# Tail of the kernel: moving the last sub-block's low-part split, its accumulation order and its output stores to other engines

A Trainium2 kernel in raw Bass, reviewed for correctness before it was run.

## The reference

~~~python
import numpy as np
import jax
import jax.numpy as jnp
def _softmax(x, axis=-1):
    return jax.nn.softmax(x, axis=axis)
def _gelu(x):
    return jax.nn.gelu(x, approximate=True)
def _silu(x):
    return jax.nn.silu(x)
def _sigmoid(x):
    return jax.nn.sigmoid(x)
def _layernorm(x, axis=-1, eps=1e-05):
    m = jnp.mean(x, axis=axis, keepdims=True)
    v = jnp.var(x, axis=axis, keepdims=True)
    return (x - m) / jnp.sqrt(v + eps)
def _scatter_add(tgt, idx, src, axis=0):
    return tgt.at[idx].add(src)
def _segment_sum(src, seg, n):
    return jax.ops.segment_sum(src, seg, n)
kernel_name = 'mk_flamingo_gated_d1_seqx_r4_4e4fe0'
def setup_inputs(seed: int=0):
    np.random.seed(seed)
    _w = jnp.asarray
    def _rec_inputs():
        import jax
        import jax.numpy as jnp
        _rk = jax.random.key(seed)
        x = 7.22e-05 + 1 * jax.random.normal(jax.random.fold_in(_rk, 1), (2, 1024, 256), jnp.float32)
        _lenS = 1024 - jax.random.randint(jax.random.fold_in(_rk, 7), (2,), 0, max(1, 1024 // 4) + 1, jnp.int32)
        _lenS2 = 64 - jax.random.randint(jax.random.fold_in(_rk, 8), (2,), 0, max(1, 64 // 4) + 1, jnp.int32)
        _ctx_768P = jax.random.normal(jax.random.fold_in(_rk, 11), (2, 16, 192), jnp.float32)
        _ctx_768c = jax.random.dirichlet(jax.random.fold_in(_rk, 511), 0.3 * jnp.ones((16,), jnp.float32), (2, 64))
        _ctx_768t = jnp.einsum('bsk,bkd->bsd', _ctx_768c, _ctx_768P)
        _ctx_768t = _ctx_768t * jax.lax.rsqrt(jnp.mean(jnp.square(_ctx_768t)) + 1e-12) * 0.953939
        ctx_768 = -0.000191848 + 0.999787 * (_ctx_768t + 0.3 * jax.random.normal(jax.random.fold_in(_rk, 611), (2, 64, 192), jnp.float32))
        _g = jax.random.normal(jax.random.fold_in(_rk, 9001), (2, 1), jnp.float32)
        _g = jnp.sign(_g) * jnp.maximum(jnp.abs(_g), 1.0) + (_g == 0) * 1.0
        g_xattn = _g[0]
        g_ffn = _g[1]
        return (x, ctx_768, g_xattn, g_ffn)
    x, ctx_768, g_xattn, g_ffn = _rec_inputs()
    def _L0_xattn_setup():
        import jax, jax.numpy as jnp
        import numpy as np
        DIM = 256
        CTX_DIM = 192
        H = 16
        DH = 64
        INNER = H * DH
        EPS = 1e-05
        def layer_norm(x, gamma, beta):
            mu = jnp.mean(x, axis=-1, keepdims=True)
            var = jnp.mean(jnp.square(x - mu), axis=-1, keepdims=True)
            return (x - mu) * jax.lax.rsqrt(var + EPS) * gamma + beta
        key = jax.random.key(seed)
        ks = jax.random.split(key, 8)
        B, N, M = (4, 512, 512)
        x = jax.random.normal(ks[0], (B, N, DIM), dtype=jnp.float32)
        context = jax.random.normal(ks[1], (B, M, CTX_DIM), dtype=jnp.float32)
        g_x = jnp.ones((DIM,), jnp.float32)
        b_x = jnp.zeros((DIM,), jnp.float32)
        g_c = jnp.ones((CTX_DIM,), jnp.float32)
        b_c = jnp.zeros((CTX_DIM,), jnp.float32)
        Wq = jax.random.normal(ks[2], (DIM, INNER), dtype=jnp.float32) / np.sqrt(DIM)
        Wk = jax.random.normal(ks[3], (CTX_DIM, INNER), dtype=jnp.float32) / np.sqrt(CTX_DIM)
        Wv = jax.random.normal(ks[4], (CTX_DIM, INNER), dtype=jnp.float32) / np.sqrt(CTX_DIM)
        Wo = jax.random.normal(ks[5], (INNER, DIM), dtype=jnp.float32) / np.sqrt(INNER)
        return {'x': x, 'context': context, 'g_x': g_x, 'b_x': b_x, 'g_c': g_c, 'b_c': b_c, 'Wq': Wq, 'Wk': Wk, 'Wv': Wv, 'Wo': Wo}
    _L0_xattn_all = _L0_xattn_setup()
    _L0_xattn_in = {k: v for k, v in _L0_xattn_all.items() if k in ('g_x', 'b_x', 'g_c', 'b_c', 'Wq', 'Wk', 'Wv', 'Wo')}
    del _L0_xattn_all
    def _L0_ffn_setup():
        import jax, jax.numpy as jnp
        import numpy as np
        TOP_K = 2
        def gelu(x):
            return jax.nn.gelu(x, approximate=False)
        key = jax.random.key(seed)
        ks = jax.random.split(key, 6)
        B, L, D, H, E, S = (4, 512, 256, 512, 8, 2)
        sd = 0.02
        return {'x': jax.random.normal(ks[0], (B, L, D), dtype=jnp.float32), 'router_w': jax.random.normal(ks[1], (D, E), dtype=jnp.float32) * sd, 'router_b': jnp.zeros((E,), dtype=jnp.float32), 'w1': jax.random.normal(ks[2], (E, D, H), dtype=jnp.float32) * sd, 'b1': jnp.zeros((E, H), dtype=jnp.float32), 'w2': jax.random.normal(ks[3], (E, H, D), dtype=jnp.float32) * sd, 'b2': jnp.zeros((E, D), dtype=jnp.float32), 'sw1': jax.random.normal(ks[4], (S, D, H), dtype=jnp.float32) * sd, 'sb1': jnp.zeros((S, H), dtype=jnp.float32), 'sw2': jax.random.normal(ks[5], (S, H, D), dtype=jnp.float32) * sd, 'sb2': jnp.zeros((S, D), dtype=jnp.float32)}
    _L0_ffn_all = _L0_ffn_setup()
    _L0_ffn_in = {k: v for k, v in _L0_ffn_all.items() if k in ('router_w', 'router_b', 'w1', 'b1', 'w2', 'b2', 'sw1', 'sb1', 'sw2', 'sb2')}
    del _L0_ffn_all
    return {'x': x, 'ctx_768': ctx_768, 'g_xattn': g_xattn, 'g_ffn': g_ffn, 'L0_xattn_g_x': _L0_xattn_in['g_x'], 'L0_xattn_b_x': _L0_xattn_in['b_x'], 'L0_xattn_g_c': _L0_xattn_in['g_c'], 'L0_xattn_b_c': _L0_xattn_in['b_c'], 'L0_xattn_Wq': _L0_xattn_in['Wq'], 'L0_xattn_Wk': _L0_xattn_in['Wk'], 'L0_xattn_Wv': _L0_xattn_in['Wv'], 'L0_xattn_Wo': _L0_xattn_in['Wo'], 'L0_ffn_router_w': _L0_ffn_in['router_w'], 'L0_ffn_router_b': _L0_ffn_in['router_b'], 'L0_ffn_w1': _L0_ffn_in['w1'], 'L0_ffn_b1': _L0_ffn_in['b1'], 'L0_ffn_w2': _L0_ffn_in['w2'], 'L0_ffn_b2': _L0_ffn_in['b2'], 'L0_ffn_sw1': _L0_ffn_in['sw1'], 'L0_ffn_sb1': _L0_ffn_in['sb1'], 'L0_ffn_sw2': _L0_ffn_in['sw2'], 'L0_ffn_sb2': _L0_ffn_in['sb2']}
def reference(x, ctx_768, g_xattn, g_ffn, L0_xattn_g_x, L0_xattn_b_x, L0_xattn_g_c, L0_xattn_b_c, L0_xattn_Wq, L0_xattn_Wk, L0_xattn_Wv, L0_xattn_Wo, L0_ffn_router_w, L0_ffn_router_b, L0_ffn_w1, L0_ffn_b1, L0_ffn_w2, L0_ffn_b2, L0_ffn_sw1, L0_ffn_sb1, L0_ffn_sw2, L0_ffn_sb2):
    import jax
    import jax.numpy as jnp
    def _L0_xattn_ref(x, context, g_x, b_x, g_c, b_c, Wq, Wk, Wv, Wo):
        import jax, jax.numpy as jnp
        import numpy as np
        DIM = 256
        CTX_DIM = 192
        H = 16
        DH = 64
        INNER = H * DH
        EPS = 1e-05
        def layer_norm(x, gamma, beta):
            mu = jnp.mean(x, axis=-1, keepdims=True)
            var = jnp.mean(jnp.square(x - mu), axis=-1, keepdims=True)
            return (x - mu) * jax.lax.rsqrt(var + EPS) * gamma + beta
        B, N, _ = x.shape
        M = context.shape[1]
        xn = layer_norm(x, g_x, b_x)
        cn = layer_norm(context, g_c, b_c)
        q = (xn @ Wq).reshape(B, N, H, DH).transpose(0, 2, 1, 3)
        k = (cn @ Wk).reshape(B, M, H, DH).transpose(0, 2, 1, 3)
        v = (cn @ Wv).reshape(B, M, H, DH).transpose(0, 2, 1, 3)
        scale = jnp.float32(1.0 / np.sqrt(DH))
        sim = jnp.einsum('bhid,bhjd->bhij', q, k) * scale
        attn = jax.nn.softmax(sim, axis=-1)
        out = jnp.einsum('bhij,bhjd->bhid', attn, v)
        out = out.transpose(0, 2, 1, 3).reshape(B, N, INNER)
        return out @ Wo
    def _L0_ffn_ref(x, router_w, router_b, w1, b1, w2, b2, sw1, sb1, sw2, sb2):
        import jax, jax.numpy as jnp
        import numpy as np
        TOP_K = 2
        def gelu(x):
            return jax.nn.gelu(x, approximate=False)
        B, L, D = x.shape
        E = router_b.shape[0]
        S = sw1.shape[0]
        xf = x.reshape(-1, D)
        sh = gelu(jnp.einsum('nd,sdh->snh', xf, sw1) + sb1[:, None, :])
        shared_out = (jnp.einsum('snh,shd->nd', sh, sw2) + sb2.sum(0)) / S
        gates = xf @ router_w + router_b
        topv, topi = jax.lax.top_k(gates, TOP_K)
        probs = jax.nn.softmax(topv, axis=-1)
        comb = jnp.einsum('nke,nk->ne', jax.nn.one_hot(topi, E, dtype=xf.dtype), probs)
        h = gelu(jnp.einsum('nd,edh->enh', xf, w1) + b1[:, None, :])
        y = jnp.einsum('enh,ehd->end', h, w2) + b2[:, None, :]
        moe_out = jnp.einsum('ne,end->nd', comb, y)
        return (shared_out + moe_out).reshape(B, L, D)
    x = x + jnp.tanh(g_xattn[0]) * _L0_xattn_ref(_layernorm(x, axis=-1), ctx_768, L0_xattn_g_x, L0_xattn_b_x, L0_xattn_g_c, L0_xattn_b_c, L0_xattn_Wq, L0_xattn_Wk, L0_xattn_Wv, L0_xattn_Wo)
    x = x + jnp.tanh(g_ffn[0]) * _L0_ffn_ref(_layernorm(x, axis=-1), L0_ffn_router_w, L0_ffn_router_b, L0_ffn_w1, L0_ffn_b1, L0_ffn_w2, L0_ffn_b2, L0_ffn_sw1, L0_ffn_sb1, L0_ffn_sw2, L0_ffn_sb2)
    return x
_drawn_inputs = setup_inputs
def setup_inputs(seed=0):
    import zlib
    import numpy as np
    out = dict(_drawn_inputs(seed))
    spreads = {'L0_xattn_g_x': (1.0, 0.2),
     'L0_xattn_b_x': (0.0, 0.496),
     'L0_xattn_g_c': (1.0, 0.2),
     'L0_xattn_b_c': (0.0, 0.1),
     'L0_ffn_router_b': (0.0, 0.1),
     'L0_ffn_b1': (0.0, 0.529),
     'L0_ffn_b2': (0.0, 0.1),
     'L0_ffn_sb1': (0.0, 0.498),
     'L0_ffn_sb2': (0.0, 0.1)}
    factors = {}
    for name, (base, spread) in spreads.items():
        noise = np.random.default_rng([zlib.crc32(name.encode()), seed]).standard_normal(out[name].shape)
        drawn = base * np.exp(spread * noise) if base else spread * noise
        out[name] = jnp.asarray(drawn.astype(out[name].dtype))
    for name, factor in factors.items():
        out[name] = (out[name] * factor).astype(out[name].dtype)
    return out
~~~

## The kernel before

This version passed the check below.

Parts that the change does not touch are left out, as marked.

~~~python
import numpy as np
import concourse.bass as bass
from concourse import mybir
from contextlib import ExitStack
F32 = mybir.dt.float32
F32R = mybir.dt.float32r
I32 = mybir.dt.int32
U32 = mybir.dt.uint32
ALU = mybir.AluOpType
ACT = mybir.ActivationFunctionType
AX = mybir.AxisListType
P = 128
BATCH, SEQ, D = 2, 1024, 256
TOK = BATCH * SEQ
NT = TOK // P
TPB = SEQ // P
KD = D // P
H, DH, CTX, CDIM = 16, 64, 64, 192
NPAIR = H // 2
HJ = H * CTX
KC, CK = 2, CDIM // 2
E, S, HID = 8, 2, 512
HC = HID // P
SHC = S * HC
TOPK = 2
SLOT_TILES = TOK * TOPK // P + E - 1
SLOTS = SLOT_TILES * P
SUB = 256
TPS = SUB // P
NSUB = TOK // SUB
EARLY = 6
PAIRS = SHC // 2
BANK = 512
INNER = H * DH
EPS = 1e-5
SCALE = 1.0 / np.sqrt(DH)
BIAS_ROWS = E + S
GROUPS = ((0, 4), (4, 8), (8, NT))
RANK_TILES = NT // 2
RANKED = (slice(0, RANK_TILES), slice(RANK_TILES, NT))
LEAD = 4
GROUP_OUT = 4
NAME_TILES = (E - 1) * NT + SLOT_TILES
NAME = 3
IN_FLIGHT = 4
COPIES = 3
GAP = 32
def build(nc, x, ctx, g_xattn, g_ffn, g_x, b_x, g_c, b_c, Wq, Wk, Wv, Wo,
          router_w, router_b, w1, b1, w2, b2, sw1, sb1, sw2, sb2, out):
    st = ExitStack()
    with st:
        def sb(name, shape, dt=F32):
            return st.enter_context(nc.sbuf_tensor(name, shape, dt))
        def sem(name):
            return st.enter_context(nc.semaphore(name))
        psum = st.enter_context(nc.psum_tensor("psum", [P, 8 * BANK], F32))
        bank = [psum[:, i * BANK:(i + 1) * BANK] for i in range(8)]
        y_rows = nc.dram_tensor("y_rows", [TOK, D], F32, kind="Internal").ap()
        names = nc.dram_tensor("names", [NAME_TILES * P, NAME], F32, kind="Internal").ap()
        y_tok = nc.dram_tensor("y_tok", [TOPK * TOK + NAME_TILES * P, D], F32, kind="Internal").ap()
        HT_WORDS, W_WORDS, SW_WORDS = SHC * SUB, E * HC * D, S * KD * HID
        AT_X = 0
        AT_COLS = AT_X + NT * D
        AT_Y = AT_COLS + 2 * KD * SUB
        AT_YT = AT_Y + 2 * KC * INNER
        AT_W = AT_YT + KD * TOK
        AT_SW = AT_W + 2 * W_WORDS
        AT_STEP = AT_SW + 4 * SW_WORDS
        AT_W2 = AT_STEP + 2 * SUB * 2 + 2 * HT_WORDS
        END = AT_W2 + W_WORDS
        AT_W2_HI = AT_YT + EARLY * KD * SUB - W_WORDS
        assert AT_W2_HI >= AT_COLS
        ALIGN = 32
# ... lines 74 to 83 left out
        A_WORDS = BATCH * KD * HJ
        A = split("A", [P, BATCH, KD, HJ], AT_W, AT_W + A_WORDS)
        VW = split("VW", [P, BATCH, NPAIR, D], AT_W + 2 * A_WORDS, AT_W + 3 * A_WORDS)
# ... lines 87 to 115 left out
        NVEC, NCVEC = SHC + 2 * KD + E * HC, 2 * KC
        PADT, PADE = RANK_TILES // 2, E // 2
# ... lines 118 to 147 left out
        SUB_WORDS = 2 * KD * SUB + 4 * SUB + 2 * HT_WORDS
# ... lines 149 to 157 left out
        PAIR_WORDS = 2 * SUB
# ... lines 159 to 187 left out
        NX, NQ = 4, 2
# ... lines 189 to 245 left out
        STEPS = range(-LEAD, NT + 3)
        LOOP0, LOOP1 = LEAD, NT - LEAD
        ROWS_FIRST = (NT - 2, NT - 1, NT)
        TOGETHER = 4
        WQ_BANK, K_BANKS, VEC_BANK = 1, (5, 6), 7
        WQ_DVE, WQ_ACT = (0, 1), (2, 3)
        WARM, WARM_MORE = 16, 10
        FOLD_BANK, FOLDS = 1, 8
        FOLD_HALVES = (range(0, FOLDS // 2), range(FOLDS // 2, FOLDS))
        V_BANKS = (6, 7)
        VW_BANKS = (4, 5, 0, 1, 6, 7, 2, 3)
        VW_AHEAD, VW_FIRST = 2, 4
        VW_ORDER = ((0, 0), (0, 2), (1, 0), (1, 2), (0, 4), (0, 6), (1, 4), (1, 6))
# ... lines 259 to 270 left out
        SW_PIECES = LOOP1 - LOOP0
        SW_PIECE = 2 * SW_WORDS // SW_PIECES
        SPLIT = 2
# ... lines 274 to 278 left out
        LATER = (0, 1)
        NAMED_FIRST, NAMED_PACE, NAMED_FROM = 4, 2, 4
        DELAY = 3
        HALVES = (range(0, PAIRS // 2), range(PAIRS // 2, PAIRS))
        FIRST_PARTS = (range(0, 1), range(1, 4), range(4, 5), range(5, 7), range(7, 2 * PAIRS))
# ... lines 284 to 287 left out
        UNROLL = 8
# ... lines 289 to 304 left out
        LAST = NSUB - 1
        assert LAST == EARLY + 1
        ACC, LAST_ACC = 6, 2
        GROUPS_OUT = (3, 0, 1, 2)
# ... lines 309 to 314 left out
        def _(sp):
# ... lines 316 to 320 left out
            n = NT // NX
            sp.dma_start(xs_all[:, 0:n, :], x_rows[:, 0:n, :]).then_inc(ld_x[0], 16)
            sp.dma_start(wv_sb[0:CK], Wv.rearrange("(k p) n -> p k n", p=CK)).then_inc(ld_v, 16)
            for i in range(1, NX):
                sp.dma_start(xs_all[:, i * n:(i + 1) * n, :], x_rows[:, i * n:(i + 1) * n, :]).then_inc(ld_x[i], 16)
            sp.dma_start(wo_sb[:, :, :], Wo.rearrange("(c p) n -> p c n", p=P)).then_inc(ld_o, 16)
            sp.dma_start(sw_raw[:, 0:SW_WORDS].rearrange("p (s k n) -> p s k n", s=S, k=KD),
# ... lines 328 to 360 left out
                row = sp.snap(regs[n], min_val=0, max_val=NAME_TILES - 1)
                sp.dma_start(table[:, s, :], name_tiles[at(row)].rearrange("a p c -> p (a c)")
                             ).then_inc(table_loaded[n], 16)
            sp.wait_ge(ye_psum, SLOT_TILES)
            sp.wait_ge(y_stored[0], 16 * ((SLOT_TILES + 1) // 2))
            sp.wait_ge(y_stored[1], 16 * (SLOT_TILES // 2))
            for g in GROUPS_OUT:
                for i in range(TOPK):
                    sp.dma_start(y_got[i][:, group(g), :], y_tiles[i][:, group(g), :]).then_inc(got[g], 16)
            def store_late(c):
                for t in range(c * TPS, (c + 1) * TPS):
                    sp.wait_ge(out_ready, t - EARLY * TPS + 1)
                    sp.dma_start(out_rows[:, t, :], xs_all[:, t, :]).then_inc(out_stored, 16)
            for n, g in enumerate(GROUPS_OUT[1:]):
                sp.wait_ge(summed, n + 2)
                sp.dma_start(out_rows[:, group(g), :], xs_all[:, group(g), :]).then_inc(out_stored, 16)
                if n == 0:
                    store_late(EARLY)
            store_late(LAST)
            sp.wait_ge(out_stored, 16 * (len(GROUPS_OUT) - 1 + NT - EARLY * TPS))
        @block.gpsimd
        def _(pool):
            nc.gpsimd.memset(minus_half[:, :], -0.5).then_inc(consts_a, 1)
            nc.gpsimd.memset(eps_col[:, :], EPS).then_inc(consts_a, 1)
            nc.gpsimd.memset(ones[:, :], 1.0).then_inc(consts_a, 1)
            pool.wait_ge(consts_a, 3)
            nc.gpsimd.affine_select(out=ident[:, :], in_=ones[:, :], compare_op=ALU.is_equal, fill=0.0, base=0,
                                    pattern=[[-1, P]], channel_multiplier=1).then_inc(consts, 1)
            nc.gpsimd.affine_select(out=before[:, :], in_=ones[:, :], compare_op=ALU.is_gt, fill=0.0, base=0,
                                    pattern=[[1, P]], channel_multiplier=-1).then_inc(consts, 1)
            nc.gpsimd.memset(kbd[:, :, :, :], 0.0).then_inc(kv_zeroed, 1)
            pool.wait_ge(cmv_ready, 1)
            nc.gpsimd.tensor_scalar(vec[:, :], mvc[:, 1:2], EPS, None, ALU.add).then_inc(cve_ready, 1)
            pool.wait_ge(cve_ready, 1)
            nc.gpsimd.tensor_tensor(rc[:, :], vec[:, :], minus_half[:, 0:1], ALU.pow).then_inc(crc_ready, 1)
            nc.gpsimd.iota(iota_e_i[:, :], [[1, E]], base=0, channel_multiplier=0).then_inc(counters, 1)
            nc.gpsimd.iota(iota_tile_i[:, :], [[P, NT]], base=0, channel_multiplier=0).then_inc(counters, 1)
# ... lines 398 to 434 left out
            twice(0)
            def step(i, par, has, fixed, turn=False):
                q = 1 - par
                def scale_rows():
# ... lines 439 to 465 left out
                def split_columns():
                    if has(i + 3):
                        pool.wait_ge(xn_hi_ready, i + 4)
                        nc.gpsimd.tensor_tensor(xn_lo[:, q, :, :], xn_raw[:, q, :, :], xn_hi[:, q, :, :].bitcast(F32),
                                                ALU.subtract).then_inc(xn_ready, 1)
                if fixed == 0:
                    split_columns()
# ... lines 473 to 480 left out
                if fixed is None:
                    piece = bass.ds((i - LOOP0) * SW_PIECE, SW_PIECE)
                    pool.wait_ge(sw_hi_ready, i - (LOOP0 - 1))
                    nc.gpsimd.tensor_tensor(sw_s[1][:, piece], sw_raw[:, piece], sw_s[0][:, piece].bitcast(F32),
                                            ALU.subtract).then_inc(sw_ready, 1)
            cols_h, cols_l = early[0]
            def columns_rest(c):
                pool.wait_ge(cols_hi, c + 1)
                nc.gpsimd.tensor_tensor(cols_l[:, :, :, :], yT[:, c * TPS:(c + 1) * TPS, :, :],
                                        cols_h[:, :, :, :].bitcast(F32), ALU.subtract).then_inc(cols_ready, 1)
            turns = [(n, k, t) for n in range(len(RANKED)) for k in range(TOPK) for t in range(NT)[RANKED[n]]]
            def name(first, end):
# ... lines 493 to 502 left out
            for n in range(NAMED_FIRST, len(turns), NAMED_PACE):
                pool.wait_ge(sh_hi, NAMED_FROM + (n - NAMED_FIRST) // NAMED_PACE)
                name(n, n + NAMED_PACE)
            def gather(s):
                pool.wait_ge(table_loaded[s % IN_FLIGHT], 16 * (s // IN_FLIGHT + 1))
                if s == 0:
                    pool.wait_ge(sh_lo, (EARLY - 1) * PAIRS + 1)
                    pool.wait_ge(first_pair_used, 1)
                if s >= 2:
                    pool.wait_ge(xt_psum, s - 1)
                nc.gpsimd.indirect_dma_start(xsl[:, s % 2, :], None, y_rows,
                                             bass.IndirectOffsetOnAxis(ap=table[:, s, 0:1].bitcast(I32), axis=0)
                                             ).then_inc(xsl_loaded[s % 2], 16)
            def scatter(s):
                pool.wait_ge(ye_ready, s + 1)
                nc.gpsimd.indirect_dma_start(y_tok, bass.IndirectOffsetOnAxis(ap=table[:, s, 1:2].bitcast(I32), axis=0),
                                             ysl[:, s % 2, :], None).then_inc(y_stored[s % 2], 16)
            for kept in y_kept:
                pool.wait_ge(kept, 16 * NT // 2)
            gather(0)
            gather(1)
            for s in range(SLOT_TILES):
                if s + 2 < SLOT_TILES:
                    gather(s + 2)
                if s >= 3:
                    scatter(s - 3)
            for s in range(SLOT_TILES - 3, SLOT_TILES):
                scatter(s)
        @block.scalar
        def _(act):
            for n, v in enumerate((g_c, b_c)):
                act.dma_start(cvec_rows[n * KC:(n + 1) * KC, :], v.rearrange("(k p) -> k p", p=CK)).then_inc(ld_cvec, 16)
            act.wait_ge(consts_a, 1)
            nc.scalar.activation(warm[:, :], minus_half[:, 0:1], ACT.Exp)
            at_row = 0
            for v, n in ((sb1.rearrange("s (m p) -> (s m) p", p=P), SHC), (g_x.rearrange("(k p) -> k p", p=P), KD),
                         (b_x.rearrange("(k p) -> k p", p=P), KD), (b1.rearrange("e (m p) -> (e m) p", p=P), E * HC)):
                act.dma_start(vec_rows[at_row:at_row + n, :], v).then_inc(ld_small, 16)
                at_row += n
            act.wait_ge(cvec_psum, 1)
            act.wait_ge(cnt_psum, 1)
            nc.scalar.activation(cvec_col[:, :], bank[0][0:CK, 2 * P:2 * P + NCVEC], ACT.Copy).then_inc(cvec_ready, 1)
            act.wait_ge(cvec_ready, 1)
            for k in range(KC):
                nc.scalar.activation(cnT[0:CK, k, :], bank[0][0:CK, k * P:(k + 1) * P], ACT.Identity,
                                     bias=bc_col[:, k:k + 1], scale=gc_col[:, k:k + 1]).then_inc(cnt_ready, 1)
            def blocks(dst, n, src, scale):
                act.wait_ge(kv_psum, n + 1)
                g = n % 2
                src = src[:, :].rearrange("p (c b j) -> p c b j", c=NPAIR // 2, b=BATCH)
                for a in range(2):
                    rows = slice(a * DH, (a + 1) * DH)
                    nc.scalar.activation(dst[rows, g * 4:(g + 1) * 4, :, a * CTX:(a + 1) * CTX], src[rows],
                                         ACT.Copy, scale=float(scale)).then_inc(kv_ready, 1)
# ... lines 557 to 585 left out
            def gates():
                act.wait_ge(ld_gate, 32)
                nc.scalar.activation(tg[:, :], gate[:, :], ACT.Tanh).then_inc(tg_ready, 1)
            def step(i, par, has, fixed, turn=False):
                q = 1 - par
                def exponentials():
# ... lines 592 to 637 left out
                if fixed is None:
                    act.wait_ge(ld_sw, 32)
                    piece = bass.ds((i - LOOP0) * SW_PIECE, SW_PIECE)
                    nc.scalar.activation(sw_s[0][:, piece], sw_raw[:, piece], ACT.Copy).then_inc(sw_hi_ready, 1)
            def columns(c, buffers):
                nc.scalar.activation(buffers[0][0][:, :, :, :], yT[:, bass.ds(c * TPS, TPS), :, :], ACT.Copy
                                     ).then_inc(cols_hi, 1)
# ... lines 645 to 649 left out
            def w2_copy(e):
# ... lines 651 to 654 left out
                nc.scalar.activation(w2_s[0][:, e, :, :], w2_raw[:, e, :, :], ACT.Copy).then_inc(w2_hi_ready, 1)
            def activations(j, buffers):
                _, stage, _ = buffers
                for u in range(2):
                    last = nc.scalar.activation(stage[:, j % 2, u, :], bank[2 + j][:, u * SUB:(u + 1) * SUB], ACT.Gelu,
                                                bias=sb1_col[:, 2 * j + u:2 * j + u + 1])
                last.then_inc(sh_raw, 1)
            def activations_kept(c, j, buffers):
                _, stage, (hT_h, _) = buffers
                act.wait_ge(sh_raw, c * PAIRS + (j + 1))
                nc.scalar.activation(hT_h[:, 2 * j:2 * j + 2, :], stage[:, j % 2, :, :], ACT.Copy).then_inc(sh_hi, 1)
            def shared(c, buffers, pairs=range(PAIRS), copies=(), ahead=None):
                for j in pairs:
                    act.wait_ge(sh_psum, c * PAIRS + (j + 1))
                    if j == PAIRS - 1 and ahead:
                        ahead()
                    if not (peeled(c) and (c in (0, LAST) and j < 2)):
                        act.wait_ge(sh_lo, c * PAIRS + (j - 1))
                    activations(j, buffers)
                    activations_kept(c, j, buffers)
# ... lines 675 to 719 left out
            def step(s, par, u):
# ... lines 721 to 728 left out
                act.wait_ge(b1_ready, s + 1)
                if not peeled(s) or s >= 1:
                    act.wait_ge(ht_lo, s)
                for m in range(HC):
                    last = nc.scalar.activation(hr[:, m, :], bank[4 + par][:, m * P:(m + 1) * P], ACT.Gelu,
                                                bias=b1_cur[:, par, m:m + 1])
                last.then_inc(ht_raw, 1)
                act.wait_ge(ht_raw, s + 1)
                nc.scalar.activation(hr_hi[:, par, :, :], hr[:, :, :], ACT.Copy).then_inc(ht_hi, 1)
            act.wait_ge(sh_lo, (EARLY - 1) * PAIRS + 2)
            turned(0, 0)
            w2_copy(0)
            routed(act, step)
            output(SLOT_TILES - 2, SLOT_TILES % 2)
            columns(LAST, final)
            output(SLOT_TILES - 1, (SLOT_TILES - 1) % 2)
            shared(EARLY, late)
            shared(LAST, final)
        @block.tensor
        def _(pe):
            pe.wait_ge(consts, 2)
            def warm(times):
                for n in range(times):
                    nc.tensor.transpose(bank[VEC_BANK][:, 0:P], ident[:, :], ident[:, :])
            warm(WARM)
            def context():
                pe.wait_ge(ld_cvec, 32)
                nc.tensor.transpose(bank[0][0:CK, 2 * P:2 * P + NCVEC], cvec_rows[:, :], ident[0:NCVEC, 0:NCVEC]
                                    ).then_inc(cvec_psum, 1)
                pe.wait_ge(cn_ready, 1)
                for k in range(KC):
                    last = nc.tensor.transpose(bank[0][0:CK, k * P:(k + 1) * P], cn[:, k * CK:(k + 1) * CK], ident[:, :])
                last.then_inc(cnt_psum, 1)
            def heads(w, g, out):
                for u in range(4):
                    c = g * 4 + u
                    for k in range(KC):
# ... lines 766 to 806 left out
            def values():
# ... lines 808 to 822 left out
                pe.wait_ge(ld_b2, (2 + 2 * COPIES) * 16)
            def step(i, par, has, fixed, turn=False):
                q = 1 - par
                def weights():
# ... lines 827 to 909 left out
                if has(i):
# ... lines 911 to 915 left out
                    if fixed == 1 or not has(i + 2):
                        output(((pt_lo, VW[0]),), False, True).then_inc(o_psum, 1)
                if fixed == NT:
                    hidden_first(4)
# ... lines 920 to 925 left out
                if has(i) and has(i + 2) and fixed != 1:
                    output(((pt_lo, VW[0]),), False, True).then_inc(o_psum, 1)
                if fixed == NT:
                    project_first(1, range(1))
                    project_first_rest(0, range(1))
            def hidden(c, buffers, pairs=range(PAIRS), parts=None):
                (cols_h, cols_l), _, _ = buffers
                pe.wait_ge(cols_ready, c + 1)
# ... lines 934 to 954 left out
            def later_biases(c):
                pe.wait_ge(cur_ready, turn_of(c) + 1)
                for t in range(TPS):
                    last = nc.tensor.matmul(bank[1][:, t * D:(t + 1) * D], bias_w[:, 1, t * P:(t + 1) * P],
                                            bias_rows[:, :], start=True, stop=True)
                last.then_inc(bias_psum, 1)
            def projection(buffers, acc):
                _, _, (hT_h, hT_l) = buffers
                def products(j, h_part, w_parts, start=False, stop=False, tiles=range(TPS)):
                    for t in tiles:
                        for m in (2 * j, 2 * j + 1):
                            for w_part in w_parts:
                                last = nc.tensor.matmul(bank[acc + t][:, 0:D], h_part[:, m, t * P:(t + 1) * P],
                                                        w_part[:, m, :],
                                                        start=start and m == 2 * j and w_part is w_parts[0],
                                                        stop=stop and m == 2 * j + 1)
                        if stop:
                            last.then_inc(acc_psum, 1)
                    return last
                def add_bias(turn, slot):
                    pe.wait_ge(cur_ready, turn_of(turn) + 1)
                    for t in range(TPS):
                        nc.tensor.matmul(bank[acc + t][:, 0:D], bias_w[:, slot, t * P:(t + 1) * P], bias_rows[:, :],
                                         start=False, stop=False)
                return products, hT_h, hT_l, add_bias
            def project(c, buffers, with_bias=True, with_later=False, acc=ACC, bias=None, ahead=None):
                products, hT_h, hT_l, add_bias = projection(buffers, acc)
                turn, slot = bias or (c, 0)
                if acc == ACC:
                    pe.wait_ge(acc_free, c * TPS + TPS)
                for j in range(PAIRS):
                    if j == PAIRS - 1 and ahead:
                        ahead()
                    pe.wait_ge(sh_hi, c * PAIRS + (j + 1))
                    products(j, hT_h, sw2_s, start=(j == 0))
                    if j == 1 and with_bias:
                        add_bias(turn, slot)
                        if with_later:
                            later_biases(c)
                    if j >= 1:
                        pe.wait_ge(sh_lo, c * PAIRS + j)
                        products(j - 1, hT_l, sw2_s[0:1])
                pe.wait_ge(sh_lo, c * PAIRS + PAIRS)
                products(PAIRS - 1, hT_l, sw2_s[0:1], stop=True)
            def fold_all():
                fold(0)
                fold(1)
            COUNTS = RANK_TILES * E
            def count_choices(n, ahead, totals):
                pe.wait_ge(chosen_ready, n + 1)
                group = chosen[:, RANKED[n], :].rearrange("p t e -> p (t e)")
                nc.tensor.matmul(ahead, before[:, :], group, start=True, stop=True)
                nc.tensor.matmul(totals, ones[:, :], group, start=True, stop=True).then_inc(count_psum, 1)
            def first_counts():
                pe.wait_ge(sub_ready, NT - 1)
                count_choices(0, bank[3][:, 0:COUNTS], bank[3][:, COUNTS:2 * COUNTS])
            def hidden_first(n):
                if n == 0:
                    pe.wait_ge(sw_ready, SW_PIECES)
                if n == 1:
                    pe.wait_ge(rank_read, 1)
                hidden(0, early, parts=[(w // 2, range(w % 2, w % 2 + 1)) for w in FIRST_PARTS[n]])
            def project_first(j, tiles):
                pe.wait_ge(sh_hi, j + 1)
                products(j, hT_h, sw2_s, start=(j == 0), tiles=tiles)
            def project_first_rest(j, tiles):
                pe.wait_ge(sh_lo, j + 1)
                products(j, hT_l, sw2_s[0:1], tiles=tiles)
            products, hT_h, hT_l, _ = projection(early, ACC)
# ... lines 1024 to 1029 left out
            for j in range(2, PAIRS):
                pe.wait_ge(sh_lo, j + 1)
                products(j, hT_l, sw2_s[0:1], stop=(j == PAIRS - 1))
            count_choices(1, bank[0][:, 0:COUNTS], bank[1][:, 0:COUNTS])
            hidden(1, early)
            project(1, early, with_bias=False)
            def shared_step(c, buffers, with_later=False):
                hidden(c, buffers, range(1, 2) if with_later else HALVES[0])
                bias_columns(c, 2 if with_later else 1)
# ... lines 1039 to 1065 left out
            def last_hi(j):
                pe.wait_ge(sh_hi, last_early * PAIRS + (j + 1))
                return products(j, hT_h, sw2_s, start=(j == 0))
            def last_lo(j):
                pe.wait_ge(sh_lo, last_early * PAIRS + (j + 1))
                products(j, hT_l, sw2_s[0:1], stop=(j == PAIRS - 1))
            def last_early_sub():
# ... lines 1073 to 1114 left out
                for m in range(HC):
                    last = nc.tensor.transpose(bank[4 + par][:, m * P:(m + 1) * P], hs[:, m * P:(m + 1) * P], ident[:, :])
                last.then_inc(ht_psum, 1)
            expert, fetch = experts(pe)
            fetch(0, 0)
            last_early_sub()
            pe.wait_ge(w1_ready, E)
            pe.wait_ge(sh_raw, EARLY * PAIRS)
            routed(pe, step)
            give(SLOT_TILES - 2, SLOT_TILES % 2, SLOT_TILES - 2)
            hidden(EARLY, late, range(0, 1))
            give(SLOT_TILES - 1, (SLOT_TILES - 1) % 2, SLOT_TILES - 1)
            hidden(EARLY, late, range(1, PAIRS))
            bias_columns(EARLY, 2)
            hidden(LAST, final)
            pe.wait_ge(ye_ready, SLOT_TILES)
            project(EARLY, late)
            pe.wait_ge(sh_raw, LAST * PAIRS + TPS)
            project(LAST, final, acc=LAST_ACC, bias=(EARLY, 1))
        @block.vector
        def _(dve):
            dve.sem_inc(acc_free, 2)
            nc.vector.memset(b2_rows[:, :], 0.0).then_inc(rows_zeroed, 1)
            dve.wait_ge(ld_ctx, 16)
            nc.vector.bn_stats(stc[:, :], ctx_sb[:, :]).then_inc(cst_ready, 1)
            dve.wait_ge(cst_ready, 1)
            nc.vector.bn_aggr(mvc[:, :], stc[:, :]).then_inc(cmv_ready, 1)
            dve.wait_ge(crc_ready, 1)
            nc.vector.tensor_scalar(cn[:, :], ctx_sb[:, :], mvc[:, 0:1], rc[:, 0:1], ALU.subtract, ALU.mult
                                    ).then_inc(cn_ready, 1)
            TABLES = 10
            def rank_tables():
                for r in (*run_t[0], *run_t[1], *run_e):
                    nc.vector.memset(r[:, :, :] if len(r.shape) == 3 else r[:, :], 0.0).then_inc(tables_ready, 1)
                dve.wait_ge(counters, 4)
                nc.vector.tensor_copy(iota_e[:, :], iota_e_i[:, :]).then_inc(tables_ready, 1)
                nc.vector.tensor_copy(iota_tile[:, :], iota_tile_i[:, :]).then_inc(tables_ready, 1)
# ... lines 1152 to 1155 left out
            def statistics(first, end):
                for t in range(first, end):
                    if t % (NT // NX) == 0:
                        dve.wait_ge(ld_x[t // (NT // NX)], 16)
                    nc.vector.bn_stats(st1[:, t, :], xs_all[:, t, :]).then_inc(st1_ready, 1)
            def moments(first, end):
                for t in range(first, end):
# ... lines 1163 to 1170 left out
            def fold_rest(half):
                for n in FOLD_HALVES[half]:
# ... lines 1173 to 1176 left out
                    nc.vector.tensor_tensor(part[1], bank[FOLD_BANK + n % 4].rearrange("p (c b n) -> p c b n", c=2, b=BATCH),
                                            part[0].bitcast(F32), ALU.subtract).then_inc(fold_lo, 1)
            def fold_and_statistics():
                fold_rest(1)
                statistics(*GROUPS[1])
                moments(*GROUPS[1])
            def values_rest(pieces):
                for n in pieces:
# ... lines 1185 to 1187 left out
                    nc.vector.tensor_tensor(VW[1][:, b, c:c + 2, :], bank[VW_BANKS[n]].rearrange("p (c n) -> p c n", c=2),
                                            VW[0][:, b, c:c + 2, :].bitcast(F32), ALU.subtract).then_inc(vw_lo, 1)
            def small_things():
                dve.wait_ge(ld_b2, (2 + 2 * COPIES) * 16)
# ... lines 1192 to 1197 left out
            def alone():
                dve.wait_ge(consts, 2)
            def step(i, par, has, fixed, turn=False):
                q = 1 - par
                scores = psum[:, (2 + 2 * par) * BANK:(4 + 2 * par) * BANK].rearrange("p (h j) -> p h j", h=H)
# ... lines 1203 to 1224 left out
                if has(i + 4):
# ... lines 1226 to 1232 left out
                    nc.vector.tensor_scalar(zbuf[:, par, :], xs_all[:, at(t), :].rearrange("p a d -> p (a d)"),
                                            mv1[:, at(t), 0:1].rearrange("p a d -> p (a d)"), r1[:, at(t)],
                                            ALU.subtract, ALU.mult).then_inc(z_ready, 1)
                if fixed == -2:
                    statistics(*GROUPS[2])
# ... lines 1238 to 1245 left out
                if has(i):
                    dve.wait_ge(pt_psum, i * 2 + 2)
                    dve.wait_ge(pt_hi_ready, i + 1)
                    nc.vector.tensor_tensor(pt_lo[:, :, :], psum[:, 6 * BANK:8 * BANK].rearrange("p (c n) -> p c n", c=NPAIR),
                                            pt_hi[:, :, :].bitcast(F32), ALU.subtract).then_inc(pt_lo_ready, 1)
                if turn or fixed in ROWS_FIRST:
                    rows()
# ... lines 1253 to 1279 left out
                if has(i + 2):
# ... lines 1281 to 1283 left out
                    nc.vector.tensor_tensor(Eb[par][:, :, :], scores, mx[:, par, :].unsqueeze(2).broadcast_to([P, H, CTX]),
                                            ALU.subtract).then_inc(sub_ready, 1)
                if has(i - 2):
                    alone()
# ... lines 1288 to 1292 left out
            def link(ins):
                count[0] += 1
                ins.then_inc(route, 1)
                dve.wait_ge(route, count[0])
            def columns_rest(c, buffers):
                cols_h, cols_l = buffers[0]
                dve.wait_ge(cols_hi, c + 1)
                nc.vector.tensor_tensor(cols_l[:, :, :, :], yT[:, bass.ds(c * TPS, TPS), :, :],
                                        cols_h[:, :, :, :].bitcast(F32), ALU.subtract).then_inc(cols_ready, 1)
            def hidden_rest(c, j, buffers):
                _, stage, (hT_h, hT_l) = buffers
                dve.wait_ge(sh_hi, c * PAIRS + (j + 1))
                pair = slice(2 * j, 2 * j + 2)
                nc.vector.tensor_tensor(hT_l[:, pair, :], stage[:, j % 2, :, :], hT_h[:, pair, :].bitcast(F32),
                                        ALU.subtract).then_inc(sh_lo, 1)
            def choose(n):
                g = RANKED[n]
                if n == 0:
                    dve.wait_ge(tables_ready, TABLES)
                dve.wait_ge(top_kept, 2 * (n + 1) * RANK_TILES)
                nc.vector.tensor_tensor(dif[:, g], val[:, g, 1], val[:, g, 0], ALU.subtract).then_inc(dif_ready, 1)
                for k in range(TOPK):
                    link(nc.vector.tensor_tensor(oh[:, k, g, :], iota_e[:, :].unsqueeze(1).broadcast_to([P, RANK_TILES, E]),
                                                 idx[:, g, k].unsqueeze(2).broadcast_to([P, RANK_TILES, E]), ALU.is_equal))
                nc.vector.tensor_tensor(chosen[:, g, :], oh[:, 0, g, :], oh[:, 1, g, :], ALU.add).then_inc(chosen_ready, 1)
            def weigh(n):
# ... lines 1319 to 1325 left out
                nc.vector.tensor_scalar(named[:, :, g, 2], prob[:, :, g], tg[:, 1:2], None, ALU.mult
                                        ).then_inc(weights_kept, 1)
            def read_counts(n, ahead, totals):
                g = RANKED[n]
                ahead, totals = (v.rearrange("p (t e) -> p t e", t=RANK_TILES) for v in (ahead, totals))
# ... lines 1331 to 1333 left out
                nc.vector.tensor_copy(run_t[n][0][:, PADT:, :], totals).then_inc(runs_ready, 1)
                nc.vector.tensor_tensor(place[:, g, :], ahead, tot[:, g, :], ALU.subtract).then_inc(rank_read, 1)
            def rank(n):
                g = RANKED[n]
# ... lines 1338 to 1355 left out
            COUNTS = RANK_TILES * E
# ... lines 1357 to 1369 left out
            def bias_split(c, steps=1):
# ... lines 1371 to 1374 left out
                part = bias_w[GAP:2 * GAP, 0:steps, :]
                nc.vector.tensor_tensor(part, src[GAP:2 * GAP], part.bitcast(F32), ALU.subtract).then_inc(cur_ready, 1)
            def add_shared(c, t, done):
                dve.wait_ge(acc_psum, c * TPS + (t + 1))
# ... lines 1379 to 1435 left out
            def w2_rest(e):
                dve.wait_ge(w2_hi_ready, W2_SPLIT.index(e) + 1)
                nc.vector.tensor_tensor(w2_s[1][:, e, :, :], w2_raw[:, e, :, :], w2_s[0][:, e, :, :].bitcast(F32),
                                        ALU.subtract).then_inc(w2_ready, 1)
            def w1_rest(e):
                dve.wait_ge(w1_hi_ready, e + 1)
                nc.vector.tensor_tensor(w1_s[1][:, e, :, :], w1_raw[:, e, :, :], w1_s[0][:, e, :, :].bitcast(F32),
                                        ALU.subtract).then_inc(w1_ready, 1)
            def hidden_rests(c, buffers, with_later=False, rests=(), ahead=None):
                for j in range(PAIRS):
                    hidden_rest(c, j, buffers)
# ... lines 1447 to 1452 left out
                if with_later:
                    add_later(c)
            def rests(c):
                return ([lambda e=e: w1_rest(e) for e in W1_LO.get(c, ())]
                        + [lambda e=e: w2_rest(e) for e in W2_LO.get(c, ())])
# ... lines 1458 to 1468 left out
            def turned(s, par):
                dve.wait_ge(xt_hi, s + 1)
                nc.vector.tensor_tensor(xsT_lo[:, :, :], bank[par][:, 0:D].rearrange("p (k n) -> p k n", k=KD),
                                        xsT_hi[:, :, :].bitcast(F32), ALU.subtract).then_inc(xt_lo, 1)
            def hidden_left(s, par):
                dve.wait_ge(ht_hi, s + 1)
# ... lines 1475 to 1496 left out
            w2_rest(7)
            routed(dve, step, {1: lambda: w2_rest(0), 2: late_start})
            hidden_left(SLOT_TILES - 1, (SLOT_TILES - 1) % 2)
            def add_got(n):
                g = GROUPS_OUT[n]
                dve.wait_ge(got[g], 16 * TOPK)
                nc.vector.tensor_tensor(y_got[0][:, group(g), :], y_got[0][:, group(g), :], y_got[1][:, group(g), :],
                                        ALU.add).then_inc(pair_summed, 1)
                dve.wait_ge(pair_summed, n + 1)
                nc.vector.tensor_tensor(xs_all[:, group(g), :], xs_all[:, group(g), :], y_got[0][:, group(g), :],
                                        ALU.add).then_inc(summed, 1)
            def add_last(c, acc):
                for t in range(TPS):
                    dve.wait_ge(acc_psum, c * TPS + (t + 1))
                    nc.vector.scalar_tensor_tensor(xs_all[:, c * TPS + t, :], bank[acc + t][:, 0:D], half_tg[:, 0:1],
                                                   xs_all[:, c * TPS + t, :], ALU.mult, ALU.add).then_inc(out_ready, 1)
            columns_rest(LAST, final)
            hidden_rests(EARLY, late)
            hidden_rests(LAST, final, rests=[lambda: add_got(0)])
            dve.wait_ge(summed, 1)
            add_got(1)
            add_last(EARLY, ACC)
            add_got(2)
            add_got(3)
            add_last(LAST, LAST_ACC)
_INS = ['x', 'ctx_768', 'g_xattn', 'g_ffn', 'L0_xattn_g_x', 'L0_xattn_b_x', 'L0_xattn_g_c', 'L0_xattn_b_c', 'L0_xattn_Wq',
        'L0_xattn_Wk', 'L0_xattn_Wv', 'L0_xattn_Wo', 'L0_ffn_router_w', 'L0_ffn_router_b', 'L0_ffn_w1', 'L0_ffn_b1',
        'L0_ffn_w2', 'L0_ffn_b2', 'L0_ffn_sw1', 'L0_ffn_sb1', 'L0_ffn_sw2', 'L0_ffn_sb2']
def kernel(**inputs):
    import numpy as _np
    import concourse.bacc as _bacc
    from concourse import mybir as _mybir
    from concourse.bass_utils import run_bass_kernel_spmd as _run
    nc = _bacc.Bacc("TRN2", target_bir_lowering=False, num_devices=1)
    arrays, args = {}, []
    for name in _INS:
        a = _np.ascontiguousarray(inputs[name])
        arrays[f"in_{name}"] = a
        args.append(nc.dram_tensor(f"in_{name}", a.shape, _mybir.dt.from_np(a.dtype), kind="ExternalInput").ap())
    out = nc.dram_tensor("out_0", (BATCH, SEQ, D), F32, kind="ExternalOutput").ap()
# ... lines 1537 to 1540 left out
~~~

## The change

The change shortens the tail after the routed experts. The low halves of the last sub-block's hidden activations are computed on GpSimd, which is idle after its scatters, so VectorE can begin adding the gathered expert rows sooner. TensorE finishes the last projection one token tile at a time, so the first tile can be added and stored while the second is still accumulating. The two last stores are issued from the ScalarE queue, so they do not queue behind the group stores on SP.

~~~diff
--- before.py
+++ after.py
@@ -375,9 +375,8 @@
                 sp.wait_ge(summed, n + 2)
                 sp.dma_start(out_rows[:, group(g), :], xs_all[:, group(g), :]).then_inc(out_stored, 16)
                 if n == 0:
                     store_late(EARLY)
-            store_late(LAST)
             sp.wait_ge(out_stored, 16 * (len(GROUPS_OUT) - 1 + NT - EARLY * TPS))
         @block.gpsimd
         def _(pool):
             nc.gpsimd.memset(minus_half[:, :], -0.5).then_inc(consts_a, 1)
@@ -527,8 +526,15 @@
                 if s >= 3:
                     scatter(s - 3)
             for s in range(SLOT_TILES - 3, SLOT_TILES):
                 scatter(s)
+            _, final_stage, (final_h, final_l) = final
+            pool.wait_ge(sh_lo, LAST * PAIRS)
+            for j in range(PAIRS):
+                pool.wait_ge(sh_hi, LAST * PAIRS + (j + 1))
+                pair = slice(2 * j, 2 * j + 2)
+                nc.gpsimd.tensor_tensor(final_l[:, pair, :], final_stage[:, j % 2, :, :], final_h[:, pair, :].bitcast(F32),
+                                        ALU.subtract).then_inc(sh_lo, 1)
         @block.scalar
         def _(act):
             for n, v in enumerate((g_c, b_c)):
                 act.dma_start(cvec_rows[n * KC:(n + 1) * KC, :], v.rearrange("(k p) -> k p", p=CK)).then_inc(ld_cvec, 16)
@@ -743,8 +749,11 @@
             columns(LAST, final)
             output(SLOT_TILES - 1, (SLOT_TILES - 1) % 2)
             shared(EARLY, late)
             shared(LAST, final)
+            for t in range(LAST * TPS, NT):
+                act.wait_ge(out_ready, t - EARLY * TPS + 1)
+                act.dma_start(out_rows[:, t, :], xs_all[:, t, :]).then_inc(out_stored, 16)
         @block.tensor
         def _(pe):
             pe.wait_ge(consts, 2)
             def warm(times):
@@ -976,14 +985,14 @@
                     for t in range(TPS):
                         nc.tensor.matmul(bank[acc + t][:, 0:D], bias_w[:, slot, t * P:(t + 1) * P], bias_rows[:, :],
                                          start=False, stop=False)
                 return products, hT_h, hT_l, add_bias
-            def project(c, buffers, with_bias=True, with_later=False, acc=ACC, bias=None, ahead=None):
+            def project(c, buffers, with_bias=True, with_later=False, acc=ACC, bias=None, ahead=None, by_tiles=False):
                 products, hT_h, hT_l, add_bias = projection(buffers, acc)
                 turn, slot = bias or (c, 0)
                 if acc == ACC:
                     pe.wait_ge(acc_free, c * TPS + TPS)
-                for j in range(PAIRS):
+                for j in range(PAIRS - 1 if by_tiles else PAIRS):
                     if j == PAIRS - 1 and ahead:
                         ahead()
                     pe.wait_ge(sh_hi, c * PAIRS + (j + 1))
                     products(j, hT_h, sw2_s, start=(j == 0))
@@ -993,10 +1002,19 @@
                             later_biases(c)
                     if j >= 1:
                         pe.wait_ge(sh_lo, c * PAIRS + j)
                         products(j - 1, hT_l, sw2_s[0:1])
+                if by_tiles:
+                    pe.wait_ge(sh_hi, c * PAIRS + PAIRS)
                 pe.wait_ge(sh_lo, c * PAIRS + PAIRS)
-                products(PAIRS - 1, hT_l, sw2_s[0:1], stop=True)
+                if by_tiles:
+                    for t in range(TPS):
+                        tile = range(t, t + 1)
+                        products(PAIRS - 1, hT_h, sw2_s, tiles=tile)
+                        products(PAIRS - 2, hT_l, sw2_s[0:1], tiles=tile)
+                        products(PAIRS - 1, hT_l, sw2_s[0:1], stop=True, tiles=tile)
+                else:
+                    products(PAIRS - 1, hT_l, sw2_s[0:1], stop=True)
             def fold_all():
                 fold(0)
                 fold(1)
             COUNTS = RANK_TILES * E
@@ -1129,9 +1147,9 @@
             hidden(LAST, final)
             pe.wait_ge(ye_ready, SLOT_TILES)
             project(EARLY, late)
             pe.wait_ge(sh_raw, LAST * PAIRS + TPS)
-            project(LAST, final, acc=LAST_ACC, bias=(EARLY, 1))
+            project(LAST, final, acc=LAST_ACC, bias=(EARLY, 1), by_tiles=True)
         @block.vector
         def _(dve):
             dve.sem_inc(acc_free, 2)
             nc.vector.memset(b2_rows[:, :], 0.0).then_inc(rows_zeroed, 1)
@@ -1511,11 +1529,11 @@
                     nc.vector.scalar_tensor_tensor(xs_all[:, c * TPS + t, :], bank[acc + t][:, 0:D], half_tg[:, 0:1],
                                                    xs_all[:, c * TPS + t, :], ALU.mult, ALU.add).then_inc(out_ready, 1)
             columns_rest(LAST, final)
             hidden_rests(EARLY, late)
-            hidden_rests(LAST, final, rests=[lambda: add_got(0)])
+            add_got(0)
+            add_got(1)
             dve.wait_ge(summed, 1)
-            add_got(1)
             add_last(EARLY, ACC)
             add_got(2)
             add_got(3)
             add_last(LAST, LAST_ACC)
~~~

## The check

The check is the build for the chip, then a run in the instruction-level simulator with its race detector on. The run must end, and the outputs must be finite and agree with the reference within bounds. The ways it can end:

A. it passes
B. a data race: two accesses to the same memory (SBUF, PSUM or DRAM) that nothing orders, a PSUM bank conflict among them
C. a semaphore race: a wait that different increments can meet, or an increment or clear that is not ordered with a wait and can change what the wait sees
D. deadlock or hang: instructions wait on each other for ever, whether the build finds the cycle, the simulator stops, or the run times out
E. NaN or inf turns up in an output or on the way
F. wrong values: finite, but they differ from the reference by more than the check allows
G. a read of memory that was never written or still holds another tile's data, or an access out of bounds
H. the build refuses the kernel: no space, an operand or instruction that the hardware rules do not allow, or a check of the builder such as low-precision accumulation
I. the chip stops the program with an error

## The review, before the run

Constants: PAIRS = 4, TPS = 2, NT = 16, EARLY = 6, LAST = 7, SLOT_TILES = 39.

**`sh_lo`, now fed by two engines.** This is the riskiest place.
- VectorE gives increments 1 to 28, through EARLY. GpSimd gives 29 to 32.
- `pool.wait_ge(sh_lo, LAST * PAIRS)` holds GpSimd until 28, so its first increment follows all of VectorE's. No wait can be met by a mixture of the two.
- `hidden_rests(LAST, ...)` is gone from VectorE, so the total stays 32.

**`final_l`, `final_stage`, `final_h`.**
- GpSimd waits for `sh_hi` 29 to 32, which ScalarE raises after its own `sh_raw` wait. Both the staged value and the high part are therefore complete.
- ScalarE rewrites stage slot 0 at j = 2 after `sh_lo` 29, and slot 1 at j = 3 after 30. These are exactly GpSimd's reads of pairs 0 and 1.
- TensorE reads `final_l` only after `sh_lo` waits.
- If `final_l` lies over older data, waiting for 28 carries VectorE's history and `sh_hi` 29 carries ScalarE's and TensorE's. That matches the ordering VectorE had for its first write.
- VectorE's later pairs might also have gained ordering from `add_got(0)`. A dependence on that would need an odd overlap with the y buffers, and the layout is not shown.

**Operands.** All three tensors are in SBUF, with `[P, 2, SUB]` slices on both sides. GpSimd already performs the same subtract against a `.bitcast(F32)` high part for `xn_lo`, `cols_l` and `sw_s[1]`, so the operation and dtypes are accepted.

**Projection by tiles.**
- The loop runs j = 0, 1, 2. It issues high products 0 to 2, the bias at j = 1, and low products 0 and 1.
- After `sh_hi` 32 and `sh_lo` 32, each tile adds high 3, low 2 and low 3. No product is lost or repeated.
- `start` occurs once per bank. Only the final low product has `stop=True`, so `acc_psum` still rises to 15 and then 16.
- The order of summation changes only at fp32 rounding level.

**PSUM banks.**
- The last projection uses banks 2 and 3 after `pe.wait_ge(sh_raw, LAST * PAIRS + TPS)` = 30, so ScalarE has finished reading both.
- ScalarE may still read banks 4 and 5, and VectorE may still read 6 and 7 for EARLY.
- VectorE reads bank 2 after `acc_psum` 15 while TensorE writes bank 3. These do not collide.

**VectorE order.**
- `add_got(0)` updates tiles 12 to 15. `dve.wait_ge(summed, 1)` stands before `add_last(EARLY, ACC)`, and the LAST additions come later still.
- Each `add_got` keeps its `got` and `pair_summed` waits.
- The `bias_split` for EARLY is not visible. It probably sits inside `hidden_rests`, and the EARLY call remains.

**Stores.**
- ScalarE waits for `out_ready` 3 and 4 for tiles 14 and 15, which are `add_last(LAST)`'s increments.
- `out_stored` receives 3 group stores, 2 EARLY stores and 2 ScalarE stores: 7 × 16 = 112. The only wait is `16 * (3 + 16 - 12)` = 112. It needs every increment, so two issuing queues create no ambiguity.

**Deadlock.**
- GpSimd reaches the new code after its scatters. Those need `ye_ready` 39, which ScalarE's `output` raises before `shared(EARLY, late)`.
- ScalarE's wait for 29 needs only GpSimd, `sh_hi` 29 and VectorE's EARLY rests.
- VectorE may block in `add_got` for SP's loads, but those need only the scatters and `ye_psum`. TensorE's LAST work no longer depends on VectorE after EARLY.
- No cycle is left.

**Names.** `final` is already used by three engine functions. `out_rows` is now used by ScalarE as well as SP. Its definition is in an omitted part, and a definition local to the SP function would break the build.

Least trust: the hand-over of `sh_lo` and `final_l` to GpSimd, because the memory layout is hidden. The visible ordering closes it.

Chances: A 89%, B 4%, C 2%, D 1%, E 0.5%, F 1%, G 0.5%, H 1.5%, I 0.5%.

Forecast: A

## The result

The version passed the check. It also gave the right result on a Trainium2 chip.

## An earlier try

An earlier version of this change failed with a semaphore race:

~~~text
SemaphoreRace: Pool (I-1412) increments semaphore 212:sh_lo from 29 to 30 and is not ordered after Activation (I-2408)'s wait for it >= 29, which can be met by DVE (I-7218) (incremented it to 27), DVE (I-7220) (incremented it to 28) and also by DVE (I-7218) (incremented it to 27) and this update: on hardware the wait may pass after either.
~~~

From that version to this one:

~~~diff
--- before.py
+++ after.py
@@ -522,18 +522,19 @@
             gather(1)
             for s in range(SLOT_TILES):
                 if s + 2 < SLOT_TILES:
                     gather(s + 2)
                 if s >= 3:
                     scatter(s - 3)
             for s in range(SLOT_TILES - 3, SLOT_TILES):
                 scatter(s)
             _, final_stage, (final_h, final_l) = final
+            pool.wait_ge(sh_lo, LAST * PAIRS)
             for j in range(PAIRS):
                 pool.wait_ge(sh_hi, LAST * PAIRS + (j + 1))
                 pair = slice(2 * j, 2 * j + 2)
                 nc.gpsimd.tensor_tensor(final_l[:, pair, :], final_stage[:, j % 2, :, :], final_h[:, pair, :].bitcast(F32),
                                         ALU.subtract).then_inc(sh_lo, 1)
         @block.scalar
         def _(act):
             for n, v in enumerate((g_c, b_c)):
                 act.dma_start(cvec_rows[n * KC:(n + 1) * KC, :], v.rearrange("(k p) -> k p", p=CK)).then_inc(ld_cvec, 16)
~~~

## Which parts matter

Each of these was run through the same check:

- the change without its part at lines 531 to 531 (from `@block.scalar`) of the kernel before: deadlocked ("DeadlockException: Deadlock detected! / simulate(): machine quiescent with 42 timeline(s) still parked — deadlock: /   core 0 I-2400: parked on SemWait { wait: SyncWait { sync_type: semaphore, id: 212, ant_name: Some("sh_lo"), wait_mode: sem_ge_imm, wait_value: Some(29), wait_reg: None }, receive_overhead_ns: 8 }")
- the change without its part at lines 997 to 998 (from `pe.wait_ge(sh_lo, c * PAIRS + PAIRS)`) of the kernel before: passed the check

## Why

**`sh_lo` with two incrementing engines.** This place decides the result, and the earlier try shows it.

- VectorE now raises `sh_lo` to 28: four pairs for each of sub-blocks 0 to 6. GpSimd raises it from 29 to 32.
- `pool.wait_ge(sh_lo, LAST * PAIRS)` is a wait for 28, placed before GpSimd's first subtract. Every VectorE increment is in before any GpSimd increment, so each value has one meaning.

The earlier try lacked only that line and failed with a semaphore race. Its remaining gate was `sh_hi`, which ScalarE raises, and `sh_hi` does not say that VectorE has finished EARLY's low parts. The tool says that ScalarE's wait for 29 could be met with VectorE's increment to 28, or without it through GpSimd's second increment; by count, GpSimd's first is needed in both cases.

That wait is in `shared(LAST, final)` at j = 2, where `c * PAIRS + (j - 1)` is 28 + 1.

**The four subtracts are the only source of 29 to 32.** With the GpSimd block left out, the run deadlocked with a timeline parked on `sh_lo` at 29.

- In code order, ScalarE's waiter at j = 2 follows its high parts for LAST's pairs 0 and 1. TensorE has its own wait for 29 in `project(LAST, ...)` at j = 1.
- The holder should be GpSimd's subtract for pair 0, which was no longer in the program. This is a missing increment, not a cycle.
- The printed line does not name the engine of the parked instruction.

**Reuse of `final_stage`.** ScalarE rewrites slot 0 at j = 2 after 29 and slot 1 at j = 3 after 30. GpSimd raises those values after reading pairs 0 and 1. GpSimd in turn reads only after `pool.wait_ge(sh_hi, LAST * PAIRS + (j + 1))`.

**Accumulation by tiles.** By count nothing is lost. The loop gives high 0, 1, 2 and low 0, 1; the tile loop gives high 3, low 2 and low 3. Only the last call has `stop=True`, so `acc_psum` reaches 15 and then 16, as `add_last` expects.

The runs do not prove that sum complete. With the part at lines 997 to 998 left out, the loop still stops at `PAIRS - 1` if the other parts stayed as printed. High 3 and low 2 would then be missing for LAST, yet the check passed. On that reading, the bounds do not notice this loss, and only the count in the code vouches for the sum.

**Banks 2 and 3.** `pe.wait_ge(sh_raw, LAST * PAIRS + TPS)` waits for 30, so ScalarE has read both banks before TensorE overwrites them. VectorE reads bank 2 after `acc_psum` 15 while TensorE finishes bank 3.

**Stores and row sums.** ScalarE's two stores wait for `out_ready` 3 and 4. The final wait is 16 × 7 = 112, and exactly seven stores feed it, so two issuing queues leave no ambiguity. On VectorE, `dve.wait_ge(summed, 1)` still precedes `add_last(EARLY, ACC)`.

**Not settled.** The memory layout and several helpers are omitted, so the absence of an unordered overlap with `final_l` rests on the pass itself. No run isolates the moved stores or the new VectorE order.

## On a chip

This version also gave the right result on a Trainium2 chip, so what stays open is time: nothing shown says whether the tail became shorter. The Trainium skill's "GPSIMD Engine Reference" puts two-input elementwise work at about twice VectorE's time and describes SBUF interfaces shared with VectorE, so the moved subtracts may cost more than they free.

## The review in hindsight

The forecast was right. The deciding step was "`pool.wait_ge(sh_lo, LAST * PAIRS)` holds GpSimd until 28, so its first increment follows all of VectorE's. No wait can be met by a mixture of the two." The earlier try confirms it: without that one line, the check reports just such a mixture.

The review also did well to settle the by-tiles sum by counting products. The run without the change's part at lines 997 to 998 suggests that the check would have passed with some of them missing, so the value bounds could not have replaced that count. The stage-slot values, 29 and 30, were counted correctly as well.

No real flaw shows. The remaining doubt about the hidden layout was stated as such.

## What to carry to other kernels

When the last part of a series of semaphore increments moves to another engine and a wait below the total could be met by a mixture of the two engines' increments, order the new engine's first increment after the old engine's last one, for example by making the new engine wait for the old engine's final count. A wait on a third engine's progress does not by itself give that order, and the race detector can then find waits that either engine can meet. Count the increments left after the move, because a removed source with no replacement parks each wait above the count that is left. When an accumulation is reordered, count each product by hand, since a pass within bounds may not show that one is missing.
